# A change to a kernel

A Trainium2 kernel in raw Bass. Each change is traced through the code before it is run; then its result is given, and at the end why.

## The inputs

From the reference program:

~~~python
kernel_name = 'mk_gps_d1_gnn_r8_4760b7'
~~~

The reference program's inputs, by name, type and shape:

~~~text
x: float32 [6250, 256]
src: int32 [206250]
dst: int32 [206250]
L0_gnn_W: float32 [256, 256]
L0_gnn_b: float32 [256]
L0_gnn_a_src: float32 [4, 64]
L0_gnn_a_dst: float32 [4, 64]
L0_mix_Wqkv: float32 [768, 256]
L0_mix_ln1_g: float32 [256]
L0_mix_ln1_b: float32 [256]
L0_mix_W1: float32 [256, 256]
L0_mix_b1: float32 [256]
L0_mix_W2: float32 [256, 256]
L0_mix_b2: float32 [256]
L0_mix_ln2_g: float32 [256]
L0_mix_ln2_b: float32 [256]
L0_ffn_sW1: float32 [256, 256]
L0_ffn_sb1: float32 [256]
L0_ffn_sW2: float32 [256, 128]
L0_ffn_sb2: float32 [128]
L0_ffn_sW3: float32 [128, 256]
L0_ffn_sb3: float32 [256]
L0_ffn_eW1: float32 [4, 256, 128]
L0_ffn_eb1: float32 [4, 128]
L0_ffn_eW2: float32 [4, 128, 64]
L0_ffn_eb2: float32 [4, 64]
L0_ffn_eW3: float32 [4, 64, 256]
L0_ffn_eb3: float32 [4, 256]
L0_ffn_gW: float32 [256, 4]
L0_ffn_gb: float32 [4]
~~~

## The kernel

This version passes the check below. Parts that the changes do not touch are left out, as marked.

~~~python
import numpy as np
import concourse.bass as bass
from concourse import mybir
from contextlib import ExitStack
F32, BF16, I32, U16 = mybir.dt.float32, mybir.dt.bfloat16, mybir.dt.int32, mybir.dt.uint16
ALU = mybir.AluOpType
ACT = mybir.ActivationFunctionType
AX = mybir.AxisListType
ds = bass.ds
P = 128
N, C, H = 6250, 256, 4
HD = C // H
E_ALL = 206250
NB = -(-N // P)
TAIL = N - (NB - 1) * P
BATCH = 4
NBP = -(-NB // BATCH) * BATCH
ITERS = NBP // BATCH
TAIL_BATCH, LAST_BATCH = ITERS - 1, ITERS - 2
W4 = BATCH * P
NBK = NB + 1
TE = -(-E_ALL // P)
TE_LAST = E_ALL - (P - 1) * TE
SUB = 31
SUBS = (16, 15)
FIRST_UNITS, PART_UNITS = 2, 10
PARTS = (TE // SUB - FIRST_UNITS) // PART_UNITS
PART = PART_UNITS * SUB
G = 2
GR = G * P
GROUPS = 4
LOTS = 6
IT_MAX = -(-((E_ALL + NB * (GR - 1)) // GR) // (LOTS * GROUPS)) + 2 * ITERS
NG = (IT_MAX * LOTS + 4) * GROUPS
BLK_COLS = -(-NG // P)
LIST = (NG + 1) * GR
TB = C + H
NO_NODE = 200.0
NO_TARGET = NBP * P
TINY_SUM, BOUND_GAP, LOWER_BY, MAX_SWEEPS = 1e-20, 46.0, 40.0, 16000
EPS_LN, EPS_ATTN, SLOPE = 1e-5, 1e-6, 0.2
MH, MD = 8, 32
KVC = 132
SH1, SH2, EH1, EH2, NE = 256, 128, 128, 64, 4
BUCKETS_A_TURN = 10
assert NB - (ITERS - 1) * BATCH == 1
assert NBP - NB >= 2
assert TE == (FIRST_UNITS + PARTS * PART_UNITS) * SUB and sum(SUBS) == SUB
assert NBK % BUCKETS_A_TURN == 0 and NB <= NBK < P
def wait_freed(engine, semaphore, count):
    if not (isinstance(count, int) and count == 0):
        engine.wait_ge(semaphore, count)
def first_and_rest(engine, count, body):
    body(0)
    with engine.Fori(1, count) as it:
        body(it)
def stage_sort_and_mix(nc, A, sh):
    ctx = ExitStack()
    with ctx:
        sb = lambda name, shape, dt=F32: ctx.enter_context(nc.sbuf_tensor(name, shape, dt))
        sem = lambda name: ctx.enter_context(nc.semaphore(name))
        x = sb("x_all", [P, NBP, C])
        xn = sb("xn_all", [P, NBP, C])
        ident, iota_row, ones_row = sh["ident"], sh["iota_row"], sh["ones_row"]
        node_col = sh["node_col"]
        banks = [ctx.enter_context(nc.psum_tensor(f"bank1_{i}", [P, 512], F32)) for i in range(8)]
        pos = sb("pos", [P, TE], I32)
        payload = sb("payload", [P, TE, 2], I32)
        spare = xn[:, :, :].rearrange("p b c -> p (b c)")
        at = [0]
        def carve(words):
            at[0] += words
            return spare[:, at[0] - words:at[0]]
        src_i = carve(TE).bitcast(I32)
        dst_i = carve(TE).bitcast(I32)
        int_tmp = carve(TE).bitcast(I32)
        bucket = carve(TE // 2).bitcast(BF16)
        hit = [carve(TE // 2).bitcast(BF16) for i in range(2)]
        running = [carve(PART).bitcast(I32) for i in range(2)]
        places = carve(PART).bitcast(I32)
        pad_rows = carve(2 * (LIST // (2 * P))).rearrange("p (r w) -> p r w", w=2)
        grp_cmp = carve(BLK_COLS * (NB - 1))
        assert at[0] <= NBP * C
        counts = sb("counts", [P, NBK])
        totals = sb("totals", [P, NBK])
        grp_i = sb("grp_i", [P, NBK], I32)
        grp_end = sb("grp_end", [P, NBK])
        base = sb("base", [P, NBK])
        carry = sb("carry", [P, NBK])
        grp_no = sb("grp_no", [P, BLK_COLS])
        grp_blk = sb("grp_blk", [P, BLK_COLS])
        grp_blk_i = sb("grp_blk_i", [P, BLK_COLS], I32)
        it_cmp = sb("it_cmp", [P, ITERS, IT_MAX])
        it_end = sb("it_end", [P, ITERS + 1])
        it_least = sb("it_least", [P, ITERS])
        before = sb("before", [P, P])
        ones_sq = sb("ones_sq", [P, P])
        stage_pos = [sb(f"stage_pos{i}", [P, SUBS[i]], I32) for i in range(2)]
        stage_pay = [sb(f"stage_pay{i}", [P, SUBS[i], 2], I32) for i in range(2)]
        NW = 3 * C + 3 * C
        w_nat = sb("w_nat", [P, NW // P, C])
        wT = sb("wT", [P, 2, NW])
# ... lines 103 to 128 left out
        x1 = sb("x1", [P, BATCH, C])
        (s_pads_set, s_src, s_dst, s_x, s_w, s_misc, s_fill, s_filled, s_const) = map(sem, (
            "s_pads_set", "s_src", "s_dst", "s_x", "s_w", "s_misc", "s_fill", "s_filled", "s_const"))
        (s_counts, s_base, s_pos, s_staged0, s_staged1, s_scat0, s_scat1, s_blk, s_blkd, s_blkr) = map(sem, (
            "s_counts", "s_base", "s_pos", "s_staged0", "s_staged1", "s_scat0", "s_scat1", "s_blk", "s_blkd", "s_blkr"))
        (s_wtr, s_wtc, s_gw, s_gwc, s_kv0) = map(sem, ("s_wtr", "s_wtc", "s_gw", "s_gwc", "s_kv0"))
        (s_var, s_std, s_xn, s_tr, s_xT, s_g, s_wh, s_tab, s_kv, s_kmin, s_kexp, s_vc, s_kk, s_acc, s_nd) = map(sem, (
            "s_var", "s_std", "s_xn", "s_tr", "s_xT", "s_g", "s_wh", "s_tab", "s_kv", "s_kmin", "s_kexp", "s_vc",
# ... lines 137 to 139 left out
                            "s_x1", "s_tr3", "s_xT3", "s_h", "s_h1", "s_y2", "s_y2r"))
        s_dve, s_pool, s_xc, s_mixed, s_mout, s_zero_row = map(sem, (
            "s_dve", "s_pool", "s_xc", "s_mixed", "s_mout", "s_zero_row"))
        s_staged, s_scat = (s_staged0, s_staged1), (s_scat0, s_scat1)
        block = ctx.enter_context(nc.Block())
        @block.sync
        def _(sp):
            sp.wait_ge(s_pads_set, 4)
            for dst, src, s in ((src_i, A["src"], s_src), (dst_i, A["dst"], s_dst)):
                sp.dma_start(dst[0:P - 1, :], src[0:(P - 1) * TE].rearrange("(p t) -> p t", t=TE)).then_inc(s, 16)
                sp.dma_start(dst[P - 1:P, 0:TE_LAST],
                             src[(P - 1) * TE:E_ALL].rearrange("(p t) -> p t", p=1)).then_inc(s, 16)
            sp.dma_start(w_nat[:, 0:6, :], A["L0_mix_Wqkv"].rearrange("(a p) c -> p a c", p=P)).then_inc(s_w, 16)
            for i, name in enumerate(("L0_gnn_W", "L0_mix_W1", "L0_mix_W2")):
                sp.dma_start(w_nat[:, 6 + 2 * i:8 + 2 * i, :],
                             A[name].rearrange("(a p) c -> p a c", p=P)).then_inc(s_w, 16)
            for i, name in enumerate(("L0_gnn_a_dst", "L0_gnn_a_src")):
                for h in range(H):
                    sp.dma_start(a_mat[HD * (h % 2):HD * (h % 2) + HD, h // 2, H * i + h:H * i + h + 1],
                                 A[name][h, :].rearrange("(d a) -> d a", a=1)).then_inc(s_misc, 16)
            sp.dma_start(b_row[:, 0:C], A["L0_gnn_b"].rearrange("(a c) -> a c", a=1)).then_inc(s_misc, 16)
            sp.dma_start(b2_row[:, :], A["L0_mix_b2"].rearrange("(a c) -> a c", a=1)).then_inc(s_misc, 16)
            for dst, name in ((b_col, "L0_gnn_b"), (b1_col, "L0_mix_b1")):
                for a in range(2):
                    sp.dma_start(dst[:, a:a + 1],
                                 A[name][a * P:(a + 1) * P].rearrange("(p a) -> p a", a=1)).then_inc(s_misc, 16)
            for i, name in enumerate(("ln1_g", "ln1_b", "ln2_g", "ln2_b")):
                sp.dma_start(ln[:, i, :], A["L0_mix_" + name].partition_broadcast(P)).then_inc(s_misc, 16)
            sp.dma_start(x[:, 0:NB - 1, :],
                         A["x"][0:(NB - 1) * P, :].rearrange("(b p) c -> p b c", p=P)).then_inc(s_x, 16)
            sp.dma_start(x[0:TAIL, NB - 1, :], A["x"][(NB - 1) * P:N, :]).then_inc(s_x, 16)
            sp.dma_start(sh["table"][NO_TARGET:NO_TARGET + 1, :],
                         x[0:1, NB:NB + 2, :].rearrange("p b c -> p (b c)")[:, 0:TB]).then_inc(s_zero_row, 16)
            sp.wait_ge(s_fill, 2)
            for half in range(2):
                sp.dma_start(sh["list"][half * (LIST // 2):(half + 1) * (LIST // 2), :]
                             .rearrange("(p r) w -> p r w", p=P), pad_rows.bitcast(I32)).then_inc(s_filled, 16)
            def columns(it):
                first = 0
                for half, n in enumerate(SUBS):
                    wait_freed(sp, s_scat[half], it * (16 * n))
                    sp.dma_start(stage_pos[half][:, :], pos[:, ds(it * SUB + first, n)]).then_inc(s_staged[half], 16)
                    sp.dma_start(stage_pay[half][:, :, :], payload[:, ds(it * SUB + first, n), :])\
                        .then_inc(s_staged[half], 16)
                    first += n
            sp.wait_ge(s_pos, 1)
            first_and_rest(sp, FIRST_UNITS, columns)
            sp.wait_ge(s_blk, 1)
            sp.dma_start(sh["blk_dram"].rearrange("(p r) -> p r", r=BLK_COLS), grp_blk_i[:, :]).then_inc(s_blkd, 16)
            sp.wait_ge(s_blkd, 16)
            sp.dma_start(sh["blk"][0:1, :], sh["blk_dram"].rearrange("(a g) -> a g", a=1)).then_inc(s_blkr, 16)
            sp.wait_ge(s_blkr, 16)
            sp.wait_ge(s_zero_row, 16)
            for part in range(PARTS):
                sp.wait_ge(s_pos, part + 2)
                first = FIRST_UNITS + part * PART_UNITS
                with sp.Fori(first, first + PART_UNITS) as it:
                    columns(it)
        @block.gpsimd
        def _(pool):
            g = nc.gpsimd
            done = [0]
            def step(ins):
                done[0] += 1
                ins.then_inc(s_pool, 1)
                pool.wait_ge(s_pool, done[0])
            step(g.memset(ident[:, :], 0.0))
            step(g.affine_select(out=ident[:, :], in_=ident[:, :], compare_op=ALU.not_equal, fill=1.0, base=0,
                                 pattern=[[-1, P]], channel_multiplier=1))
            step(g.memset(ones_sq[:, :], 1.0))
            step(g.affine_select(out=before[:, :], in_=ones_sq[:, :], compare_op=ALU.is_gt, fill=0.0, base=0,
                                 pattern=[[1, P]], channel_multiplier=-1))
            step(g.iota(iota_row[:, :], [[1, P]], base=0, channel_multiplier=0, allow_small_or_imprecise_dtypes=True))
            step(g.iota(node_col[:, :], [[1, 1]], base=0, channel_multiplier=1, allow_small_or_imprecise_dtypes=True))
            step(g.iota(grp_no[:, :], [[1, BLK_COLS]], base=0, channel_multiplier=BLK_COLS,
                        allow_small_or_imprecise_dtypes=True))
            step(g.affine_select(out=tail_rows[:, :], in_=ones_sq[:, 0:1], compare_op=ALU.is_gt, fill=0.0, base=TAIL,
                                 pattern=[[0, 1]], channel_multiplier=-1))
            g.memset(ones_row[:, :], 1.0).then_inc(s_const, 1)
            g.memset(pad_rows[:, :, 0].bitcast(I32), NO_TARGET).then_inc(s_fill, 1)
            g.memset(pad_rows[:, :, 1], NO_NODE).then_inc(s_fill, 1)
            due = [pool.alloc_register(f"due_staged{half}") for half in range(2)]
            for half in range(2):
                pool.reg_mov(due[half], 32)
            pool.wait_ge(s_filled, 32)
            with pool.Fori(0, TE // SUB) as it:
                for half, n in enumerate(SUBS):
                    pool.wait_ge(s_staged[half], due[half])
                    pool.reg_add(due[half], due[half], 32)
                    for t in range(n):
                        g.indirect_dma_start(sh["list"], bass.IndirectOffsetOnAxis(ap=stage_pos[half][:, t:t + 1], axis=0),
                                             stage_pay[half][:, t, :], None).then_inc(s_scat[half], 16)
            for half, n in enumerate(SUBS):
                pool.wait_ge(s_scat[half], 16 * n * (TE // SUB))
        @block.vector
        def _(dve):
            v = nc.vector
            done = [0]
            def step(ins):
                done[0] += 1
                ins.then_inc(s_dve, 1)
                dve.wait_ge(s_dve, done[0])
            last_t = slice(TE_LAST, TE)
            v.memset(src_i[96:P, last_t], NB * P).then_inc(s_pads_set, 1)
            v.memset(dst_i[96:P, last_t], 0).then_inc(s_pads_set, 1)
            v.memset(a_mat[:, :, :], 0.0).then_inc(s_pads_set, 1)
            v.memset(x[:, NB - 1:NBP, :], 0.0).then_inc(s_pads_set, 1)
            dve.wait_ge(s_src, 32)
            step(v.tensor_scalar(int_tmp, src_i, 7, None, ALU.logical_shift_right))
            step(v.tensor_copy(bucket, int_tmp))
            dve.wait_ge(s_const, 1)
            with dve.Fori(0, NBK // BUCKETS_A_TURN) as turn:
                for i in range(BUCKETS_A_TURN):
                    b = turn * BUCKETS_A_TURN + i
                    if i >= 2:
                        dve.wait_ge(s_counts, b - 1)
                    v.tensor_scalar(hit[i % 2], bucket, iota_row[:, ds(b, 1)], 0.0, ALU.is_equal, ALU.add,
                                    accum_out=counts[:, ds(b, 1)]).then_inc(s_counts, 1)
                dve.wait_ge(s_counts, (turn + 1) * BUCKETS_A_TURN)
            step(v.tensor_scalar(int_tmp, src_i, P - 1, None, ALU.bitwise_and))
            step(v.tensor_copy(payload[:, :, 1].bitcast(F32), int_tmp))
            dve.wait_ge(s_dst, 32)
            step(v.tensor_copy(payload[:, :, 0], dst_i))
            dve.wait_ge(s_base, 1)
            step(v.tensor_scalar(totals[:, :], banks[7][:, 0:NBK], float(GR - 1), None, ALU.add))
            step(v.tensor_copy(grp_i[:, :], totals[:, :]))
            step(v.tensor_scalar(grp_i[:, :], grp_i[:, :], GR.bit_length() - 1, None, ALU.logical_shift_right))
            step(v.tensor_copy(totals[:, :], grp_i[:, :]))
            step(v.tensor_tensor_scan(grp_end[:, :], totals[:, :], totals[:, :], 0.0, ALU.add, ALU.bypass))
            step(v.tensor_copy(tail_groups[:, :], totals[:, NB - 1:NB]))
            step(v.tensor_scalar(grp_end[:, 0:NB - 1], grp_end[:, 0:NB - 1], tail_groups[:, 0:1], None, ALU.add))
            step(v.tensor_copy(grp_end[:, NB - 1:NB], tail_groups[:, :]))
            step(v.tensor_tensor(totals[:, :], grp_end[:, :], totals[:, :], ALU.subtract))
            step(v.memset(totals[:, NB:NBK], float(NG)))
            step(v.scalar_tensor_tensor(base[:, :], totals[:, :], float(GR), banks[7][:, 64:64 + NBK], ALU.mult, ALU.add))
            step(v.tensor_scalar(carry[:, :], base[:, :], -1.0, None, ALU.add))
            def part_places(first, width, number):
                def counted(ins):
                    done[0] += 1
                    ins.then_inc(s_dve, 1)
                with dve.Fori(0, NBK // BUCKETS_A_TURN) as turn:
                    done[0] = 0
                    dve.sem_clear(s_dve)
                    for pair in range(BUCKETS_A_TURN // 2):
                        buckets = [turn * BUCKETS_A_TURN + 2 * pair + i for i in range(2)]
                        so_far = 8 * pair
                        for i, b in enumerate(buckets):
                            if pair:
                                dve.wait_ge(s_dve, so_far - (0 if i else 3))
                            counted(v.tensor_scalar(hit[i][:, 0:width], bucket[:, ds(first, width)],
                                                    iota_row[:, ds(b, 1)], None, ALU.is_equal))
                        for i, b in enumerate(buckets):
                            dve.wait_ge(s_dve, so_far + 1 + i)
                            counted(v.tensor_tensor_scan(running[i][:, 0:width], hit[i][:, 0:width],
                                                         hit[i][:, 0:width], carry[:, ds(b, 1)],
                                                         ALU.add, ALU.bypass))
                        dve.wait_ge(s_dve, so_far + 3)
                        counted(v.copy_predicated(places[:, 0:width], hit[0][:, 0:width].bitcast(U16),
                                                  running[0][:, 0:width]))
                        counted(v.tensor_copy(carry[:, ds(buckets[0], 1)], running[0][:, width - 1:width]))
                        dve.wait_ge(s_dve, so_far + 4)
                        counted(v.tensor_copy(carry[:, ds(buckets[1], 1)], running[1][:, width - 1:width]))
                        dve.wait_ge(s_dve, so_far + 5)
                        counted(v.copy_predicated(places[:, 0:width], hit[1][:, 0:width].bitcast(U16),
                                                  running[1][:, 0:width]))
                    dve.wait_ge(s_dve, done[0])
                v.tensor_copy(pos[:, ds(first, width)], places[:, 0:width]).then_inc(s_pos, 1)
                dve.wait_ge(s_pos, number)
            part_places(0, FIRST_UNITS * SUB, 1)
            done[0] = 0
            dve.sem_clear(s_dve)
            ge = grp_cmp.rearrange("p (r b) -> p r b", b=NB - 1)
            step(v.tensor_tensor(ge, grp_no[:, :].unsqueeze(2).broadcast_to([P, BLK_COLS, NB - 1]),
                                 grp_end[:, 0:NB - 1].unsqueeze(1).broadcast_to([P, BLK_COLS, NB - 1]), ALU.is_ge))
# ... lines 314 to 316 left out
            step(v.tensor_tensor(grp_blk[:, :], grp_blk[:, :], grp_no[:, :], ALU.add))
            v.tensor_copy(grp_blk_i[:, :], grp_blk[:, :]).then_inc(s_blk, 1)
            for k in range(ITERS):
                last_block = BATCH * k - 1 if k else NB - 1
# ... lines 321 to 327 left out
            step(v.tensor_tensor_scan(it_cmp[:, :, 0], it_least[:, :], it_end[:, 1:ITERS + 1], 0.0, ALU.add, ALU.max))
            step(v.tensor_copy(it_end[:, 1:ITERS + 1], it_cmp[:, :, 0]))
            step(v.tensor_copy(sh["bounds"][:, :], it_end[0:1, :]))
            with dve.Fori(0, PARTS) as part:
                part_places(part * PART + FIRST_UNITS * SUB, PART, part + 2)
            done[0] = 0
            dve.sem_clear(s_dve)
            done[0] = 0
            dve.sem_clear(s_dve)
            step(v.memset(valid[:, :], 1.0))
# ... lines 338 to 342 left out
            dve.wait_ge(s_x, 32)
            dve.wait_ge(s_filled, 32)
            def one_turn(it):
                done[0] = 0
                dve.sem_clear(s_dve)
                for u in range(BATCH):
                    v.bn_stats(stats[:, u, :], x[:, ds(it * BATCH + u, 1), :].rearrange("p a c -> p (a c)"))\
                        .then_inc(s_dve, 1)
                done[0] += BATCH
                dve.wait_ge(s_dve, done[0])
                for u in range(BATCH):
                    v.bn_aggr(mv[:, u, :], stats[:, u, :]).then_inc(s_dve, 1)
                done[0] += BATCH
                dve.wait_ge(s_dve, done[0])
                v.tensor_scalar(inv[:, :], mv[:, :, 1], EPS_LN, None, ALU.add).then_inc(s_var, 1)
                dve.wait_ge(s_std, it + 1)
# ... lines 359 to 444 left out
        def _(act):
# ... lines 446 to 481 left out
            def one_turn(it):
                act.wait_ge(s_tr2, it + 1)
                for k in range(2):
                    last = s.copy(xT[:, k, :], banks[k][:, :])
                last.then_inc(s_xT2, 1)
                for m in range(2):
                    act.wait_ge(s_qmin, it * 2 + m + 1)
                    s.activation(q_min[:, m, :], q_min[:, m, :], ACT.Exp).then_inc(s_qexp, 1)
                act.wait_ge(s_var2, it * 2 + 1)
                s.activation(std[:, :], inv[:, :], ACT.Sqrt).then_inc(s_std2, 1)
                act.wait_ge(s_tr3, it + 1)
                for k in range(2):
                    last = s.copy(xT[:, k, :], banks[k][:, :])
                last.then_inc(s_xT3, 1)
                for m in range(2):
                    act.wait_ge(s_h, it * 2 + m + 1)
                    s.activation(qT[:, m, :], banks[2 + m][:, :], ACT.Gelu, bias=b1_col[:, m:m + 1]).then_inc(s_h1, 1)
                act.wait_ge(s_var2, it * 2 + 2)
                s.activation(std[:, :], inv[:, :], ACT.Sqrt).then_inc(s_std2, 1)
                if not isinstance(it, int):
                    mixed_out(it - 1)
# ... lines 503 to 508 left out
            mixed_out(ITERS - 1)
            act.wait_ge(s_mout, 16 * ITERS)
            act.wait_ge(s_tab, 16 * ITERS)
        @block.tensor
        def _(pe):
# ... lines 514 to 527 left out
            for o in range(2):
                last = t.matmul(banks[6][0:1, 16:24], b_col[:, o:o + 1], a_mat[:, o, :], start=o == 0, stop=o == 1)
            last.then_inc(s_gw, 1)
            pe.wait_ge(s_counts, NBK)
            t.matmul(banks[7][:, 0:NBK], ones_sq[:, :], counts[:, :], start=True, stop=True)
            t.matmul(banks[7][:, 64:64 + NBK], before[:, :], counts[:, :], start=True, stop=True).then_inc(s_base, 1)
            pe.wait_ge(s_gwc, 1)
            pe.wait_ge(s_kv0, 1)
            def one_turn(it):
# ... lines 537 to 542 left out
                for u in range(BATCH):
                    n = it * BATCH + u
                    wait_freed(pe, s_wh, it * BATCH + max(u - 1, 0))
                    for k in range(2):
                        t.matmul(banks[2 + u % 2][:, 0:C + 2 * H], xT[:, k, P * u:P * u + P], g_w[:, k, :],
                                 start=k == 0, stop=False)
                    t.matmul(banks[2 + u % 2][:, 0:C + 2 * H], ones_row[:, :], b_row[:, :], start=False, stop=True)\
                        .then_inc(s_g, 1)
                    wait_freed(pe, s_kk, it * BATCH + max(u - 1, 0))
                    wait_freed(pe, s_vc, it * BATCH + max(u - 1, 0))
                    for k in range(2):
                        last = t.matmul(banks[4 + u % 2][:, :], xT[:, k, P * u:P * u + P], wT[:, k, C:3 * C],
# ... lines 555 to 602 left out
def stage_edges_and_feed_forward(nc, A, sh):
    TILES = GROUPS * G
    QUAD = 4
    ctx = ExitStack()
    with ctx:
        sb = lambda name, shape, dt=F32: ctx.enter_context(nc.sbuf_tensor(name, shape, dt))
        sem = lambda name: ctx.enter_context(nc.semaphore(name))
        sems = lambda name, n: [sem(f"{name}{i}") for i in range(n)]
        banks = [ctx.enter_context(nc.psum_tensor(f"bank2_{i}", [P, 512], F32)) for i in range(8)]
        t8, ad, blk, bounds = sh["t8"], sh["ad"], sh["blk"], sh["bounds"]
        iota_row, node_col, ident = sh["iota_row"], sh["node_col"], sh["ident"]
# ... lines 614 to 644 left out
        s_dve = sem("s_dve2")
# ... lines 646 to 659 left out
        top = sb("top", [P, BATCH])
        gate = sb("gate", [P, BATCH, NE])
        gate_e = sb("gate_e", [P, BATCH, NE])
        cmp = sb("cmp", [P, BATCH, NE, NE])
        cmp2 = sb("cmp2", [P, BATCH, NE, NE])
        wgt = sb("wgt", [P, BATCH, NE])
        wT = sb("wT3", [NE + 1, W4])
        h2, he1, he2 = sb("h2", [P, W4]), sb("he1", [P, NE, W4]), sb("he2", [P, 2, W4])
# ... lines 668 to 678 left out
        def is_tail(batch):
            return isinstance(batch, int) and batch == TAIL_BATCH
# ... lines 681 to 781 left out
        def _(pool):
            g = nc.gpsimd
            pool.wait_ge(s_max, 2)
            g.partition_all_reduce(ad_top[:, :], ad_max[:, :], P, sh["RMAX"]).then_inc(s_top, 1)
            due = [pool.alloc_register(f"due_col{l}") for l in range(LOTS)]
            for l in range(LOTS):
                pool.reg_mov(due[l], 16)
            def gathers(it, l):
                wait_freed(pool, s_mul[l], it * GROUPS)
                pool.wait_ge(s_col[l], due[l])
                pool.reg_add(due[l], due[l], 16)
                for t in range(TILES):
                    g.indirect_dma_start(
                        gathered[:, l, t, :], None, sh["table"],
                        bass.IndirectOffsetOnAxis(ap=col[l][:, t // G, t % G, 0:1], axis=0)).then_inc(s_gath[l], 16)
            def sweep_gathers(group):
                take(pool, w_col, 16)
                for k in range(G):
                    g.indirect_dma_start(
                        sweep_rows[:, k, :], None, sh["table"],
                        bass.IndirectOffsetOnAxis(ap=sweep_col[:, k, 0:1], axis=0)).then_inc(w_rows, 16)
            gathers(0, 0)
            pool.wait_ge(s_plan, 1)
            collect(pool, sweep_gathers)
            for l in range(1, LOTS):
                gathers(0, l)
            g.memset(expert_rows[:, :], 1.0).then_inc(s_pool, 1)
            pool.wait_ge(s_pool, 1)
            g.affine_select(out=expert_rows[:, :], in_=expert_rows[:, :], compare_op=ALU.is_ge, fill=0.0, base=0,
                            pattern=[[1, NE * EH2]], channel_multiplier=-EH2).then_inc(s_pool, 1)
            pool.wait_ge(s_pool, 2)
            g.affine_select(out=expert_rows[:, :], in_=expert_rows[:, :], compare_op=ALU.is_gt, fill=0.0, base=EH2,
                            pattern=[[-1, NE * EH2]], channel_multiplier=EH2).then_inc(s_set, 1)
            g.memset(lower[:, :, :], 1.0).then_inc(s_pool, 1)
            pool.wait_ge(s_pool, 3)
            g.affine_select(out=lower[:, :, :], in_=lower[:, :, :], compare_op=ALU.is_gt, fill=0.0, base=0,
                            pattern=[[1, NE], [-1, NE]], channel_multiplier=0).then_inc(s_set, 1)
            end = pool.value_load(bounds[0:1, ITERS:ITERS + 1], min_val=2, max_val=IT_MAX - 1)
            with pool.Fori(1, end) as it:
                for l in range(LOTS):
                    gathers(it, l)
            with pool.Fori(end, pool.snap(end + 1)) as it:
                for l in range(2):
                    gathers(it, l)
# ... lines 826 to 1067 left out
        def _(dve):
            v = nc.vector
            done = [0]
            def step(ins):
                done[0] += 1
                ins.then_inc(s_dve, 1)
                dve.wait_ge(s_dve, done[0])
# ... lines 1075 to 1170 left out
            def piece(slot, it):
# ... lines 1172 to 1176 left out
                def step(ins):
                    ff_done[0] += 1
                    ins.then_inc(s_ff, 1)
                    dve.wait_ge(s_ff, turn * FF_STEPS + ff_done[0])
# ... lines 1181 to 1239 left out
                elif slot == 9:
                    for a in range(2):
                        dve.wait_ge(s_he2, turn * 2 + a + 1)
                        dve.wait_ge(s_wb, turn * 2 + a + 1)
                        v.tensor_tensor(he2[:, a, 0:w], he2[:, a, 0:w], (f0, f3)[a][:, 0:w], ALU.mult).then_inc(s_hw, 1)
                elif slot == PIECES - 1:
                    assert ff_done[0] == FF_STEPS
                    for u in range(n):
                        dve.wait_ge(s_o, before + u + 1)
                        v.tensor_tensor(xo[:, u, :], x[:, u, :], out_banks[u][:, 0:C], ALU.add).then_inc(s_x, 1)
            weigh(0, 0)
# ... lines 1251 to 1256 left out
PIECES = 2 * LOTS
FF_STEPS = 16
def graph_layer(nc, A):
    ctx = ExitStack()
    with ctx:
        sb = lambda name, shape, dt=F32: ctx.enter_context(nc.sbuf_tensor(name, shape, dt))
        sh = {
            "ident": sb("ident", [P, P]), "iota_row": sb("iota_row", [P, P]), "ones_row": sb("ones_row", [1, P]),
            "node_col": sb("node_col", [P, 1]),
            "t8": sb("t8", [P, NBP, 2 * H]),
            "ad": sb("ad", [P, NBP, H]),
            "blk": sb("blk", [1, P * BLK_COLS], I32),
            "bounds": sb("bounds", [1, ITERS + 1], I32),
            "table": nc.dram_tensor("table", (NBP * P + 1, TB), F32, kind="Internal").ap(),
            "mixed": nc.dram_tensor("mixed", (NBP * P, C), F32, kind="Internal").ap(),
            "edge_scores": nc.dram_tensor("edge_scores", (LIST, H), F32, kind="Internal").ap(),
            "list": nc.dram_tensor("edge_list", (LIST, 2), I32, kind="Internal").ap(),
            "blk_dram": nc.dram_tensor("blk_dram", (P * BLK_COLS,), I32, kind="Internal").ap(),
            "RMAX": bass.bass_isa.ReduceOp.max,
        }
        stage_sort_and_mix(nc, A, sh)
        stage_edges_and_feed_forward(nc, A, sh)
_INS = ["x", "src", "dst", "L0_gnn_W", "L0_gnn_b", "L0_gnn_a_src", "L0_gnn_a_dst", "L0_mix_Wqkv", "L0_mix_ln1_g",
# ... lines 1280 to 1282 left out
def kernel(**inputs):
# ... lines 1284 to 1287 left out
    for name in _INS:
        a = np.ascontiguousarray(inputs[name])
        arrays[f"in_{name}"] = a
        args[name] = nc.dram_tensor(f"in_{name}", a.shape, mybir.dt.from_np(a.dtype), kind="ExternalInput").ap()
    args["out"] = nc.dram_tensor("out", (N, C), F32, kind="ExternalOutput").ap()
# ... lines 1293 to 1296 left out
~~~

## The check

Each version is built for the chip and then run in the instruction-level simulator with its race detector on. The run must end, and the outputs must be finite and agree with the reference within bounds. A version can fail by a data race, a semaphore race, a deadlock, NaN or inf, wrong values, a read of memory that it has not written, or a refusal by the build. The simulator fills memory that was never written with NaN and refuses most reads of bytes that still belong to an earlier tile.

## Change 1, to the kernel above

~~~diff
--- before.py
+++ after.py
@@ -21,19 +21,21 @@
 NBK = NB + 1
 TE = -(-E_ALL // P)
 TE_LAST = E_ALL - (P - 1) * TE
-SUB = 31
-SUBS = (16, 15)
-FIRST_UNITS, PART_UNITS = 2, 10
-PARTS = (TE // SUB - FIRST_UNITS) // PART_UNITS
-PART = PART_UNITS * SUB
+Q = 8
+WINDOWS = (TE + (Q - 1) * NB) // Q
+SLOTS = 2048
+PAD_SLOTS = (Q - 1) * NB
+PART, PARTS = WINDOWS // 4, 4
+DEAD = 63
 G = 2
 GR = G * P
 GROUPS = 4
 LOTS = 6
-IT_MAX = -(-((E_ALL + NB * (GR - 1)) // GR) // (LOTS * GROUPS)) + 2 * ITERS
+IT_MAX = -(-((P * WINDOWS * Q + NB * (GR - 1)) // GR) // (LOTS * GROUPS)) + 2 * ITERS
 NG = (IT_MAX * LOTS + 4) * GROUPS
 BLK_COLS = -(-NG // P)
-LIST = (NG + 1) * GR
+LIST = NG * GR
+DEAD_WINDOWS = P * WINDOWS
 TB = C + H
 NO_NODE = 200.0
 NO_TARGET = NBP * P
@@ -42,11 +44,11 @@
 MH, MD = 8, 32
 KVC = 132
 SH1, SH2, EH1, EH2, NE = 256, 128, 128, 64, 4
-BUCKETS_A_TURN = 10
 assert NB - (ITERS - 1) * BATCH == 1
 assert NBP - NB >= 2
-assert TE == (FIRST_UNITS + PARTS * PART_UNITS) * SUB and sum(SUBS) == SUB
-assert NBK % BUCKETS_A_TURN == 0 and NB <= NBK < P
+assert TE + PAD_SLOTS <= SLOTS and WINDOWS == PART * PARTS and GR % Q == 0
+assert NO_TARGET == 52 * P and NB * P <= 1 << 13 and NO_TARGET < 1 << 13
+assert NB <= NBK < P
 def wait_freed(engine, semaphore, count):
     if not (isinstance(count, int) and count == 0):
         engine.wait_ge(semaphore, count)
@@ -64,8 +66,8 @@
         ident, iota_row, ones_row = sh["ident"], sh["iota_row"], sh["ones_row"]
         node_col = sh["node_col"]
         banks = [ctx.enter_context(nc.psum_tensor(f"bank1_{i}", [P, 512], F32)) for i in range(8)]
-        pos = sb("pos", [P, TE], I32)
-        payload = sb("payload", [P, TE, 2], I32)
+        pos = sb("pos", [P, WINDOWS], I32)
+        payload = sb("payload", [P, WINDOWS * Q, 2], I32)
         spare = xn[:, :, :].rearrange("p b c -> p (b c)")
         at = [0]
         def carve(words):
@@ -73,20 +75,27 @@
             return spare[:, at[0] - words:at[0]]
         src_i = carve(TE).bitcast(I32)
         dst_i = carve(TE).bitcast(I32)
-        int_tmp = carve(TE).bitcast(I32)
+        lookup = spare[:, 0:PART * NBK].rearrange("p (w b) -> p w b", b=NBK)
+        assert PART * NBK <= 2 * TE
         bucket = carve(TE // 2).bitcast(BF16)
-        hit = [carve(TE // 2).bitcast(BF16) for i in range(2)]
-        running = [carve(PART).bitcast(I32) for i in range(2)]
-        places = carve(PART).bitcast(I32)
+        keys = [carve(SLOTS) for i in range(2)]
+        int_tmp = keys[1][:, 0:TE].bitcast(I32)
+        hit = [keys[1][:, i * (TE // 2):(i + 1) * (TE // 2)].bitcast(BF16) for i in range(2)]
         pad_rows = carve(2 * (LIST // (2 * P))).rearrange("p (r w) -> p r w", w=2)
         grp_cmp = carve(BLK_COLS * (NB - 1))
         assert at[0] <= NBP * C
+        key_of = sb("key_of", [P, NB], I32)
+        lives = sb("lives", [P, NB, Q - 1], BF16)
+        win_i = sb("win_i", [P, WINDOWS], I32)
+        win_b = sb("win_b", [P, WINDOWS])
+        pos_f = sb("pos_f", [P, PART])
+        runs = sb("runs", [P, NB])
+        run_end = sb("run_end", [P, NB])
+        shift = sb("shift", [P, NBK])
         counts = sb("counts", [P, NBK])
         totals = sb("totals", [P, NBK])
         grp_i = sb("grp_i", [P, NBK], I32)
         grp_end = sb("grp_end", [P, NBK])
-        base = sb("base", [P, NBK])
-        carry = sb("carry", [P, NBK])
         grp_no = sb("grp_no", [P, BLK_COLS])
         grp_blk = sb("grp_blk", [P, BLK_COLS])
         grp_blk_i = sb("grp_blk_i", [P, BLK_COLS], I32)
@@ -95,8 +104,6 @@
         it_least = sb("it_least", [P, ITERS])
         before = sb("before", [P, P])
         ones_sq = sb("ones_sq", [P, P])
-        stage_pos = [sb(f"stage_pos{i}", [P, SUBS[i]], I32) for i in range(2)]
-        stage_pay = [sb(f"stage_pay{i}", [P, SUBS[i], 2], I32) for i in range(2)]
         NW = 3 * C + 3 * C
         w_nat = sb("w_nat", [P, NW // P, C])
         wT = sb("wT", [P, 2, NW])
@@ -129,8 +136,8 @@
         x1 = sb("x1", [P, BATCH, C])
         (s_pads_set, s_src, s_dst, s_x, s_w, s_misc, s_fill, s_filled, s_const) = map(sem, (
             "s_pads_set", "s_src", "s_dst", "s_x", "s_w", "s_misc", "s_fill", "s_filled", "s_const"))
-        (s_counts, s_base, s_pos, s_staged0, s_staged1, s_scat0, s_scat1, s_blk, s_blkd, s_blkr) = map(sem, (
-            "s_counts", "s_base", "s_pos", "s_staged0", "s_staged1", "s_scat0", "s_scat1", "s_blk", "s_blkd", "s_blkr"))
+        (s_counts, s_runs, s_base, s_pos, s_scat, s_blk, s_blkd, s_blkr) = map(sem, (
+            "s_counts", "s_runs", "s_base", "s_pos", "s_scat", "s_blk", "s_blkd", "s_blkr"))
         (s_wtr, s_wtc, s_gw, s_gwc, s_kv0) = map(sem, ("s_wtr", "s_wtc", "s_gw", "s_gwc", "s_kv0"))
         (s_var, s_std, s_xn, s_tr, s_xT, s_g, s_wh, s_tab, s_kv, s_kmin, s_kexp, s_vc, s_kk, s_acc, s_nd) = map(sem, (
             "s_var", "s_std", "s_xn", "s_tr", "s_xT", "s_g", "s_wh", "s_tab", "s_kv", "s_kmin", "s_kexp", "s_vc",
@@ -140,7 +147,6 @@
                             "s_x1", "s_tr3", "s_xT3", "s_h", "s_h1", "s_y2", "s_y2r"))
         s_dve, s_pool, s_xc, s_mixed, s_mout, s_zero_row = map(sem, (
             "s_dve", "s_pool", "s_xc", "s_mixed", "s_mout", "s_zero_row"))
-        s_staged, s_scat = (s_staged0, s_staged1), (s_scat0, s_scat1)
         block = ctx.enter_context(nc.Block())
         @block.sync
         def _(sp):
@@ -174,27 +180,12 @@
             for half in range(2):
                 sp.dma_start(sh["list"][half * (LIST // 2):(half + 1) * (LIST // 2), :]
                              .rearrange("(p r) w -> p r w", p=P), pad_rows.bitcast(I32)).then_inc(s_filled, 16)
-            def columns(it):
-                first = 0
-                for half, n in enumerate(SUBS):
-                    wait_freed(sp, s_scat[half], it * (16 * n))
-                    sp.dma_start(stage_pos[half][:, :], pos[:, ds(it * SUB + first, n)]).then_inc(s_staged[half], 16)
-                    sp.dma_start(stage_pay[half][:, :, :], payload[:, ds(it * SUB + first, n), :])\
-                        .then_inc(s_staged[half], 16)
-                    first += n
-            sp.wait_ge(s_pos, 1)
-            first_and_rest(sp, FIRST_UNITS, columns)
             sp.wait_ge(s_blk, 1)
             sp.dma_start(sh["blk_dram"].rearrange("(p r) -> p r", r=BLK_COLS), grp_blk_i[:, :]).then_inc(s_blkd, 16)
             sp.wait_ge(s_blkd, 16)
-            sp.dma_start(sh["blk"][0:1, :], sh["blk_dram"].rearrange("(a g) -> a g", a=1)).then_inc(s_blkr, 16)
+            sp.dma_start(sh["blk"][0:1, :], sh["blk_dram"][0:NG].rearrange("(a g) -> a g", a=1)).then_inc(s_blkr, 16)
             sp.wait_ge(s_blkr, 16)
             sp.wait_ge(s_zero_row, 16)
-            for part in range(PARTS):
-                sp.wait_ge(s_pos, part + 2)
-                first = FIRST_UNITS + part * PART_UNITS
-                with sp.Fori(first, first + PART_UNITS) as it:
-                    columns(it)
         @block.gpsimd
         def _(pool):
             g = nc.gpsimd
@@ -211,6 +202,7 @@
                                  pattern=[[1, P]], channel_multiplier=-1))
             step(g.iota(iota_row[:, :], [[1, P]], base=0, channel_multiplier=0, allow_small_or_imprecise_dtypes=True))
             step(g.iota(node_col[:, :], [[1, 1]], base=0, channel_multiplier=1, allow_small_or_imprecise_dtypes=True))
+            step(g.iota(key_of[:, :], [[1, NB]], base=0, channel_multiplier=0))
             step(g.iota(grp_no[:, :], [[1, BLK_COLS]], base=0, channel_multiplier=BLK_COLS,
                         allow_small_or_imprecise_dtypes=True))
             step(g.affine_select(out=tail_rows[:, :], in_=ones_sq[:, 0:1], compare_op=ALU.is_gt, fill=0.0, base=TAIL,
@@ -218,19 +210,16 @@
             g.memset(ones_row[:, :], 1.0).then_inc(s_const, 1)
             g.memset(pad_rows[:, :, 0].bitcast(I32), NO_TARGET).then_inc(s_fill, 1)
             g.memset(pad_rows[:, :, 1], NO_NODE).then_inc(s_fill, 1)
-            due = [pool.alloc_register(f"due_staged{half}") for half in range(2)]
-            for half in range(2):
-                pool.reg_mov(due[half], 32)
             pool.wait_ge(s_filled, 32)
-            with pool.Fori(0, TE // SUB) as it:
-                for half, n in enumerate(SUBS):
-                    pool.wait_ge(s_staged[half], due[half])
-                    pool.reg_add(due[half], due[half], 32)
-                    for t in range(n):
-                        g.indirect_dma_start(sh["list"], bass.IndirectOffsetOnAxis(ap=stage_pos[half][:, t:t + 1], axis=0),
-                                             stage_pay[half][:, t, :], None).then_inc(s_scat[half], 16)
-            for half, n in enumerate(SUBS):
-                pool.wait_ge(s_scat[half], 16 * n * (TE // SUB))
+            for w in range(WINDOWS):
+                if w % PART == 0:
+                    pool.wait_ge(s_pos, w // PART + 1)
+                if w % Q == 0 and w > 4 * Q:
+                    pool.wait_ge(s_scat, 16 * (w - 4 * Q))
+                g.indirect_dma_start(sh["windows"], bass.IndirectOffsetOnAxis(ap=pos[:, w:w + 1], axis=0),
+                                     payload[:, w * Q:w * Q + Q, :].rearrange("p e w -> p (e w)"), None)\
+                    .then_inc(s_scat, 16)
+            pool.wait_ge(s_scat, 16 * WINDOWS)
         @block.vector
         def _(dve):
             v = nc.vector
@@ -240,74 +229,98 @@
                 ins.then_inc(s_dve, 1)
                 dve.wait_ge(s_dve, done[0])
             last_t = slice(TE_LAST, TE)
-            v.memset(src_i[96:P, last_t], NB * P).then_inc(s_pads_set, 1)
-            v.memset(dst_i[96:P, last_t], 0).then_inc(s_pads_set, 1)
+            v.memset(src_i[96:P, last_t], DEAD * P).then_inc(s_pads_set, 1)
+            v.memset(dst_i[96:P, last_t], NO_TARGET).then_inc(s_pads_set, 1)
             v.memset(a_mat[:, :, :], 0.0).then_inc(s_pads_set, 1)
             v.memset(x[:, NB - 1:NBP, :], 0.0).then_inc(s_pads_set, 1)
             dve.wait_ge(s_src, 32)
             step(v.tensor_scalar(int_tmp, src_i, 7, None, ALU.logical_shift_right))
             step(v.tensor_copy(bucket, int_tmp))
             dve.wait_ge(s_const, 1)
-            with dve.Fori(0, NBK // BUCKETS_A_TURN) as turn:
-                for i in range(BUCKETS_A_TURN):
-                    b = turn * BUCKETS_A_TURN + i
-                    if i >= 2:
-                        dve.wait_ge(s_counts, b - 1)
-                    v.tensor_scalar(hit[i % 2], bucket, iota_row[:, ds(b, 1)], 0.0, ALU.is_equal, ALU.add,
-                                    accum_out=counts[:, ds(b, 1)]).then_inc(s_counts, 1)
-                dve.wait_ge(s_counts, (turn + 1) * BUCKETS_A_TURN)
-            step(v.tensor_scalar(int_tmp, src_i, P - 1, None, ALU.bitwise_and))
-            step(v.tensor_copy(payload[:, :, 1].bitcast(F32), int_tmp))
+            for b in range(NB):
+                if b >= 2:
+                    dve.wait_ge(s_counts, b - 1)
+                v.tensor_scalar(hit[b % 2], bucket, iota_row[:, b:b + 1], 0.0, ALU.is_equal, ALU.add,
+                                accum_out=counts[:, b:b + 1]).then_inc(s_counts, 1)
+            dve.wait_ge(s_counts, NB)
+            step(v.tensor_scalar(runs[:, :], counts[:, 0:NB], float(Q - 1), None, ALU.add))
+            step(v.tensor_copy(grp_i[:, 0:NB], runs[:, :]))
+            step(v.tensor_scalar(grp_i[:, 0:NB], grp_i[:, 0:NB], Q.bit_length() - 1, None, ALU.logical_shift_right))
+            v.tensor_copy(runs[:, :], grp_i[:, 0:NB]).then_inc(s_runs, 1)
+            dve.wait_ge(s_runs, 1)
+            step(v.scalar_tensor_tensor(counts[:, 0:NB], runs[:, :], float(Q), counts[:, 0:NB], ALU.mult, ALU.subtract))
+            step(v.tensor_tensor(lives[:, :, :], counts[:, 0:NB].unsqueeze(2).broadcast_to([P, NB, Q - 1]),
+                                 iota_row[:, 0:Q - 1].unsqueeze(1).broadcast_to([P, NB, Q - 1]), ALU.is_gt))
+            real, rest = keys[0][:, 0:TE].bitcast(I32), keys[0][:, TE:SLOTS].bitcast(I32)
+            step(v.memset(rest, DEAD))
+            for words in (rest, key_of[:, :]):
+                step(v.tensor_scalar(words, words, 1 << 9, 13, ALU.bitwise_or, ALU.logical_shift_left))
+                step(v.tensor_scalar(words, words, NO_TARGET >> 7, 7, ALU.bitwise_or, ALU.logical_shift_left))
+            step(v.copy_predicated(rest[:, 0:PAD_SLOTS].rearrange("p (b j) -> p b j", j=Q - 1),
+                                   lives[:, :, :].bitcast(U16),
+                                   key_of[:, :].unsqueeze(2).broadcast_to([P, NB, Q - 1])))
+            step(v.tensor_scalar(real, src_i, 1 << 16, 13, ALU.bitwise_or, ALU.logical_shift_left))
             dve.wait_ge(s_dst, 32)
-            step(v.tensor_copy(payload[:, :, 0], dst_i))
+            step(v.tensor_tensor(real, real, dst_i, ALU.bitwise_or))
+            now = 0
+            for log in range(1, SLOTS.bit_length()):
+                size = 1 << log
+                half = size // 2
+                while half:
+                    of, to = keys[now], keys[1 - now]
+                    if 2 * half == size:
+                        left = of.rearrange("p (n b) -> p n b", b=size)[:, :, 0:half]
+                        right = of.rearrange("p (n b) -> p n b", b=size)[:, :, size - 1:half - 1:-1]
+                    else:
+                        left = of.rearrange("p (n t d) -> p n t d", t=2, d=half)[:, :, 0, :]
+                        right = of.rearrange("p (n t d) -> p n t d", t=2, d=half)[:, :, 1, :]
+                    low = to.rearrange("p (n t d) -> p n t d", t=2, d=half)[:, :, 0, :]
+                    high = to.rearrange("p (n t d) -> p n t d", t=2, d=half)[:, :, 1, :]
+                    done[0] += 2
+                    v.tensor_tensor(low, left, right, ALU.min).then_inc(s_dve, 1)
+                    v.tensor_tensor(high, left, right, ALU.max).then_inc(s_dve, 1)
+                    dve.wait_ge(s_dve, done[0])
+                    now = 1 - now
+                    half //= 2
+            assert now == 0
+            entries = keys[0][:, 0:WINDOWS * Q].bitcast(I32)
+            other = keys[1][:, 0:WINDOWS * Q]
+            v.tensor_scalar(win_i[:, :], entries.rearrange("p (w e) -> p w e", e=Q)[:, :, 0], 20, DEAD,
+                            ALU.logical_shift_right, ALU.bitwise_and)
+            v.tensor_scalar(payload[:, :, 0], entries, (1 << 13) - 1, None, ALU.bitwise_and)
+            step(v.tensor_scalar(other.bitcast(I32), entries, 13, P - 1, ALU.logical_shift_right, ALU.bitwise_and))
+            v.tensor_copy(win_b[:, :], win_i[:, :])
+            step(v.tensor_copy(payload[:, :, 1].bitcast(F32), other.bitcast(I32)))
+            step(v.tensor_scalar(win_b[:, :], win_b[:, :], float(NB), None, ALU.min))
+            step(v.tensor_scalar(other, payload[:, :, 0], float(NO_TARGET), NO_NODE, ALU.is_ge, ALU.mult))
+            step(v.tensor_tensor(payload[:, :, 1].bitcast(F32), payload[:, :, 1].bitcast(F32), other, ALU.add))
             dve.wait_ge(s_base, 1)
-            step(v.tensor_scalar(totals[:, :], banks[7][:, 0:NBK], float(GR - 1), None, ALU.add))
-            step(v.tensor_copy(grp_i[:, :], totals[:, :]))
-            step(v.tensor_scalar(grp_i[:, :], grp_i[:, :], GR.bit_length() - 1, None, ALU.logical_shift_right))
-            step(v.tensor_copy(totals[:, :], grp_i[:, :]))
-            step(v.tensor_tensor_scan(grp_end[:, :], totals[:, :], totals[:, :], 0.0, ALU.add, ALU.bypass))
+            step(v.tensor_scalar(totals[:, 0:NB], banks[7][:, 0:NB], float(GR // Q - 1), None, ALU.add))
+            step(v.tensor_copy(grp_i[:, 0:NB], totals[:, 0:NB]))
+            step(v.tensor_scalar(grp_i[:, 0:NB], grp_i[:, 0:NB], (GR // Q).bit_length() - 1, None,
+                                 ALU.logical_shift_right))
+            step(v.tensor_copy(totals[:, 0:NB], grp_i[:, 0:NB]))
+            step(v.tensor_tensor_scan(grp_end[:, 0:NB], totals[:, 0:NB], totals[:, 0:NB], 0.0, ALU.add, ALU.bypass))
             step(v.tensor_copy(tail_groups[:, :], totals[:, NB - 1:NB]))
             step(v.tensor_scalar(grp_end[:, 0:NB - 1], grp_end[:, 0:NB - 1], tail_groups[:, 0:1], None, ALU.add))
             step(v.tensor_copy(grp_end[:, NB - 1:NB], tail_groups[:, :]))
-            step(v.tensor_tensor(totals[:, :], grp_end[:, :], totals[:, :], ALU.subtract))
-            step(v.memset(totals[:, NB:NBK], float(NG)))
-            step(v.scalar_tensor_tensor(base[:, :], totals[:, :], float(GR), banks[7][:, 64:64 + NBK], ALU.mult, ALU.add))
-            step(v.tensor_scalar(carry[:, :], base[:, :], -1.0, None, ALU.add))
-            def part_places(first, width, number):
-                def counted(ins):
-                    done[0] += 1
-                    ins.then_inc(s_dve, 1)
-                with dve.Fori(0, NBK // BUCKETS_A_TURN) as turn:
-                    done[0] = 0
-                    dve.sem_clear(s_dve)
-                    for pair in range(BUCKETS_A_TURN // 2):
-                        buckets = [turn * BUCKETS_A_TURN + 2 * pair + i for i in range(2)]
-                        so_far = 8 * pair
-                        for i, b in enumerate(buckets):
-                            if pair:
-                                dve.wait_ge(s_dve, so_far - (0 if i else 3))
-                            counted(v.tensor_scalar(hit[i][:, 0:width], bucket[:, ds(first, width)],
-                                                    iota_row[:, ds(b, 1)], None, ALU.is_equal))
-                        for i, b in enumerate(buckets):
-                            dve.wait_ge(s_dve, so_far + 1 + i)
-                            counted(v.tensor_tensor_scan(running[i][:, 0:width], hit[i][:, 0:width],
-                                                         hit[i][:, 0:width], carry[:, ds(b, 1)],
-                                                         ALU.add, ALU.bypass))
-                        dve.wait_ge(s_dve, so_far + 3)
-                        counted(v.copy_predicated(places[:, 0:width], hit[0][:, 0:width].bitcast(U16),
-                                                  running[0][:, 0:width]))
-                        counted(v.tensor_copy(carry[:, ds(buckets[0], 1)], running[0][:, width - 1:width]))
-                        dve.wait_ge(s_dve, so_far + 4)
-                        counted(v.tensor_copy(carry[:, ds(buckets[1], 1)], running[1][:, width - 1:width]))
-                        dve.wait_ge(s_dve, so_far + 5)
-                        counted(v.copy_predicated(places[:, 0:width], hit[1][:, 0:width].bitcast(U16),
-                                                  running[1][:, 0:width]))
-                    dve.wait_ge(s_dve, done[0])
-                v.tensor_copy(pos[:, ds(first, width)], places[:, 0:width]).then_inc(s_pos, 1)
-                dve.wait_ge(s_pos, number)
-            part_places(0, FIRST_UNITS * SUB, 1)
-            done[0] = 0
-            dve.sem_clear(s_dve)
+            step(v.tensor_tensor(totals[:, 0:NB], grp_end[:, 0:NB], totals[:, 0:NB], ALU.subtract))
+            step(v.scalar_tensor_tensor(shift[:, 0:NB], totals[:, 0:NB], float(GR // Q), banks[7][:, 64:64 + NB],
+                                        ALU.mult, ALU.add))
+            step(v.tensor_tensor_scan(run_end[:, :], runs[:, :], runs[:, :], 0.0, ALU.add, ALU.bypass))
+            step(v.tensor_tensor(run_end[:, :], run_end[:, :], runs[:, :], ALU.subtract))
+            step(v.tensor_tensor(shift[:, 0:NB], shift[:, 0:NB], run_end[:, :], ALU.subtract))
+            step(v.tensor_scalar(shift[:, NB:NBK], node_col[:, :], float(WINDOWS), float(LIST // Q), ALU.mult, ALU.add))
+            for part in range(PARTS):
+                mine = slice(part * PART, (part + 1) * PART)
+                step(v.tensor_tensor(lookup, win_b[:, mine].unsqueeze(2).broadcast_to([P, PART, NBK]),
+                                     iota_row[:, 0:NBK].unsqueeze(1).broadcast_to([P, PART, NBK]), ALU.is_equal))
+                step(v.tensor_tensor(lookup, lookup, shift[:, :].unsqueeze(1).broadcast_to([P, PART, NBK]), ALU.mult))
+                step(v.tensor_reduce(pos_f[:, :], lookup, AX.X, ALU.add))
+                step(v.scalar_tensor_tensor(pos_f[:, :], pos_f[:, :], float(part * PART), iota_row[:, 0:PART],
+                                            ALU.add, ALU.add))
+                v.tensor_copy(pos[:, mine], pos_f[:, :]).then_inc(s_pos, 1)
+                dve.wait_ge(s_pos, part + 1)
             ge = grp_cmp.rearrange("p (r b) -> p r b", b=NB - 1)
             step(v.tensor_tensor(ge, grp_no[:, :].unsqueeze(2).broadcast_to([P, BLK_COLS, NB - 1]),
                                  grp_end[:, 0:NB - 1].unsqueeze(1).broadcast_to([P, BLK_COLS, NB - 1]), ALU.is_ge))
@@ -328,10 +341,6 @@
             step(v.tensor_tensor_scan(it_cmp[:, :, 0], it_least[:, :], it_end[:, 1:ITERS + 1], 0.0, ALU.add, ALU.max))
             step(v.tensor_copy(it_end[:, 1:ITERS + 1], it_cmp[:, :, 0]))
             step(v.tensor_copy(sh["bounds"][:, :], it_end[0:1, :]))
-            with dve.Fori(0, PARTS) as part:
-                part_places(part * PART + FIRST_UNITS * SUB, PART, part + 2)
-            done[0] = 0
-            dve.sem_clear(s_dve)
             done[0] = 0
             dve.sem_clear(s_dve)
             step(v.memset(valid[:, :], 1.0))
@@ -528,9 +537,9 @@
             for o in range(2):
                 last = t.matmul(banks[6][0:1, 16:24], b_col[:, o:o + 1], a_mat[:, o, :], start=o == 0, stop=o == 1)
             last.then_inc(s_gw, 1)
-            pe.wait_ge(s_counts, NBK)
-            t.matmul(banks[7][:, 0:NBK], ones_sq[:, :], counts[:, :], start=True, stop=True)
-            t.matmul(banks[7][:, 64:64 + NBK], before[:, :], counts[:, :], start=True, stop=True).then_inc(s_base, 1)
+            pe.wait_ge(s_runs, 1)
+            t.matmul(banks[7][:, 0:NB], ones_sq[:, :], runs[:, :], start=True, stop=True)
+            t.matmul(banks[7][:, 64:64 + NB], before[:, :], runs[:, :], start=True, stop=True).then_inc(s_base, 1)
             pe.wait_ge(s_gwc, 1)
             pe.wait_ge(s_kv0, 1)
             def one_turn(it):
@@ -660,8 +669,8 @@
         top = sb("top", [P, BATCH])
         gate = sb("gate", [P, BATCH, NE])
         gate_e = sb("gate_e", [P, BATCH, NE])
-        cmp = sb("cmp", [P, BATCH, NE, NE])
-        cmp2 = sb("cmp2", [P, BATCH, NE, NE])
+        cmp, cmp2 = (ad[:, :, :].rearrange("p b h -> p (b h)")[:, i * BATCH * NE * NE:(i + 1) * BATCH * NE * NE]
+                     .rearrange("p (b e f) -> p b e f", e=NE, f=NE) for i in range(2))
         wgt = sb("wgt", [P, BATCH, NE])
         wT = sb("wT3", [NE + 1, W4])
         h2, he1, he2 = sb("h2", [P, W4]), sb("he1", [P, NE, W4]), sb("he2", [P, 2, W4])
@@ -1260,17 +1269,19 @@
     ctx = ExitStack()
     with ctx:
         sb = lambda name, shape, dt=F32: ctx.enter_context(nc.sbuf_tensor(name, shape, dt))
+        edge_list = nc.dram_tensor("edge_list", ((LIST + DEAD_WINDOWS * Q) * 2,), I32, kind="Internal").ap()
         sh = {
             "ident": sb("ident", [P, P]), "iota_row": sb("iota_row", [P, P]), "ones_row": sb("ones_row", [1, P]),
             "node_col": sb("node_col", [P, 1]),
             "t8": sb("t8", [P, NBP, 2 * H]),
             "ad": sb("ad", [P, NBP, H]),
-            "blk": sb("blk", [1, P * BLK_COLS], I32),
+            "blk": sb("blk", [1, NG], I32),
             "bounds": sb("bounds", [1, ITERS + 1], I32),
             "table": nc.dram_tensor("table", (NBP * P + 1, TB), F32, kind="Internal").ap(),
             "mixed": nc.dram_tensor("mixed", (NBP * P, C), F32, kind="Internal").ap(),
             "edge_scores": nc.dram_tensor("edge_scores", (LIST, H), F32, kind="Internal").ap(),
-            "list": nc.dram_tensor("edge_list", (LIST, 2), I32, kind="Internal").ap(),
+            "list": edge_list[0:LIST * 2].rearrange("(e w) -> e w", w=2),
+            "windows": edge_list.rearrange("(q e) -> q e", e=2 * Q),
             "blk_dram": nc.dram_tensor("blk_dram", (P * BLK_COLS,), I32, kind="Internal").ap(),
             "RMAX": bass.bass_isa.ReduceOp.max,
         }
~~~

### Trace

**Step 1: hunks in order.**
- Constants: N=6250 gives NB=49, NBP=52, NBK=50, TE=1612, TE_LAST=1526. New values are Q=8, WINDOWS=1955//8=244, PAD_SLOTS=343, PART=61, PARTS=4, IT_MAX=69 (was 62), NG=1672 (was 1504), BLK_COLS=14, LIST=428032.
- Stage 1 buffers: `pos` and `payload` resized; `keys`, `lookup`, `hit`, `int_tmp` carved from `xn`; `key_of`, `lives`, `win_i`, `win_b`, `pos_f`, `runs`, `run_end`, `shift` added; `stage_*`, `base`, `carry` removed.
- Semaphores: `s_runs` and one `s_scat` replace the staged pairs.
- SP: column staging removed; the `blk` load takes NG words.
- Pool: `key_of` iota; 244 scatters of 64-byte windows.
- DVE: a sort network replaces `part_places`.
- PE: `runs` replaces `counts`, bank 7.
- Stage 2: `cmp` and `cmp2` alias `ad`.
- DRAM: flat `edge_list` with two views.

**Step 2: space and aliases in `xn`.** The carves are 1612+1612+806+4096+3344+672 = 12142 words, at most 13312. `lookup` needs 61·50=3050 words, inside the 3224 of `src_i` and `dst_i`. Their last reads are the two `real` steps, both awaited before `lookup` is written. `int_tmp` lies under `hit`; its reader `step(v.tensor_copy(bucket, int_tmp))` is awaited first. Outside `xn`, `pos` shrinks 5472 B and `payload` grows 2720 B. New tiles add about 3.7 KB, removed ones give back 772 B, and `it_cmp`, the group rows and `blk` add 932 B. Net growth is about 1.1 KB. In stage 2, `blk` adds 544 B and 512 B are saved. The totals cannot be formed from the printed lines.

**Step 3: counts and runs.** Does the count loop reuse `hit` too early? At b=2 the wait is `s_counts` ≥1, meaning b=0 has finished; at b=48 it is ≥47, covering b=46. Then `dve.wait_ge(s_counts, NB)`. `runs` is (count+7)>>3. PE waits `s_runs` 1 and reads only `runs`, so the later in-place rewrite of `counts` does not touch its operand. `iota_row` and `key_of` are finished before `s_const`, because every Pool `step` waits. This closes.

**Step 4: are the keys ordered as floats?** A real key is `(src | 1<<16) << 13 | dst`: bit 29, bucket in 20..25, node in 13..19, destination below 13. Bit 29 makes the fp32 exponent field at least 64, and everything stays below 2^30, so keys are positive normal floats whose order is integer order. A pad key is ((b|512)<<13 | 52)<<7, i.e. bit 29, bucket b, node 0, dst 6656 = NO_TARGET. Bitwise work goes through I32 views, raw bits as the Trainium skill's page on DVE scalar operands and raw-bit mode states. `lives` is `8*runs-count > j` for j=0..6, so exactly the deficit is enabled, and its bf16 1.0 is a non-zero U16 mask.

**Step 5: the network.** For size 2 the right operand is index 1 alone (`1:0:-1`); for 8 it is 7..4; for 2048 it is 2047..1024. The high half is stored without reversal, which leaves a bitonic run that the half-cleaners still sort. There are 1+…+11=66 stages, even, so `assert now == 0` holds. Both instructions of a stage read `of` and write disjoint parts of `to`, and `dve.wait_ge(s_dve, done[0])` precedes the next stage. Step −1 is a pattern that the VectorE page counts among those VectorE takes; whether the builder's slicing accepts it, the Trainium skill does not say.

**Step 6: after the sort.** Live entries fill at most 244 windows, since the sum of ceil(c/8) is at most 1955//8. `entries` therefore loses only dead slots. `win_i` and `payload[:, :, 0]` carry no increment; does the third instruction's increment cover them? DVE is a strict FIFO per the PSUM page, and the step waits for the last of the three. The same shape covers `win_b`. Pads get node 0+200, with destination NO_TARGET, matching `pad_rows`. Dead real slots get the same. Closed.

**Step 7: positions.** Totals in bank 7 are +31, >>5, giving groups of 32 windows. Position is group start·32 + windows in earlier partitions − windows of earlier buckets here + w. Dead windows use 53504+244p+w, at most 84735, in a tensor of 84736 rows. `shift[:, NB]` is written, so the multiply by zero meets finite data. Lines 314–316 and 321–327 are left out.

**Step 8: scatter.** Waits on `s_pos` come at w=0, 61, 122, 183 for 1 to 4. `payload` was finished by awaited steps before the first `s_pos` increment. `s_filled` 32 precedes the first scatter, so list filling is ordered. Indices are unique within a DMA. The end wait is 16·244=3904, the full total. Removing the SP staging removes its waits too, yet nothing now rewrites `pos` or `payload` during the scatters.

**Step 9: the throttle.** At w=40, `pool.wait_ge(s_scat, 128)` runs with 40 DMAs issued; at w=240 it asks 3328. Could different DMAs' increments meet it? The DMA page warns that intermediate values on a shared semaphore do not tell which transfer landed. Here no buffer is reused on the strength of that wait; it only limits outstanding descriptors, and data readiness rests on 3904. An ambiguity complaint from the detector remains possible, since the earlier printed Pool waits were whole-set waits. All 244 DMAs are on one Pool queue.

**Step 10: `cmp` in `ad`.** `cmp` takes words 0..63 and `cmp2` 64..127 of 208. The printed use on Pool reads `ad_max`, not `ad`. Lines that read `ad` (in 1075–1170) are left out, so an overlap with a later reader cannot be shown.

**Step 11: the `s_dve` clear and `blk`.** The remaining `sem_clear(s_dve)` follows an awaited step, so no increment is outstanding. `blk` has 1672 words, all loaded from `blk_dram[0:NG]`, whose 1792 words are written first under `s_blkd`.

**Step 12: weighing.** No certain fault emerges. The riskiest new access is the window scatter into `edge_list`, closed by `pool.wait_ge(s_scat, 16 * WINDOWS)` and the `s_filled` wait. Remaining doubts are the partial `s_scat` waits, then the alias of `ad`, then the reversed slice. A pass is the likeliest forecast.

Verdict before the run: it passes the check (chance of passing: 70 in 100).

### Result

The version failed with a semaphore race.

~~~text
SemaphoreRace: Pool (I-240) waits for semaphore $113 s_scat >= 128, which can be met by Pool (I-120) (incremented it to 16), Pool (I-123) (incremented it to 32), Pool (I-126) (incremented it to 48), Pool (I-129) (incremented it to 64), Pool (I-132) (incremented it to 80), Pool (I-135) (incremented it to 96), Pool (I-138) (incremented it to 112), Pool (I-141) (incremented it to 128) and also by Pool (I-216) (incremented it to 528), Pool (I-219) (incremented it to 544), Pool (I-222) (incremented it to 560), Pool (I-225) (incremented it to 576), Pool (I-228) (incremented it to 592), Pool (I-231) (incremented it to 608), Pool (I-234) (incremented it to 624), Pool (I-237) (incremented it to 640): on hardware the wait may pass after either.
~~~

## Trying a fix

Step 9 found the ambiguity but judged it harmless. I-120 to I-141 are windows 0 to 7, the 128 that I-240 wants at w=40; I-216 to I-237 are windows 32 to 39, also in flight. Each in-flight batch of eight needs its own semaphore, waited on in full before reuse.

~~~diff
--- before.py
+++ after.py
@@ -137,6 +137,7 @@
         (s_pads_set, s_src, s_dst, s_x, s_w, s_misc, s_fill, s_filled, s_const) = map(sem, (
             "s_pads_set", "s_src", "s_dst", "s_x", "s_w", "s_misc", "s_fill", "s_filled", "s_const"))
-        (s_counts, s_runs, s_base, s_pos, s_scat, s_blk, s_blkd, s_blkr) = map(sem, (
-            "s_counts", "s_runs", "s_base", "s_pos", "s_scat", "s_blk", "s_blkd", "s_blkr"))
+        (s_counts, s_runs, s_base, s_pos, s_blk, s_blkd, s_blkr) = map(sem, (
+            "s_counts", "s_runs", "s_base", "s_pos", "s_blk", "s_blkd", "s_blkr"))
+        s_scat = [sem(f"s_scat{i}") for i in range(5)]
         (s_wtr, s_wtc, s_gw, s_gwc, s_kv0) = map(sem, ("s_wtr", "s_wtc", "s_gw", "s_gwc", "s_kv0"))
         (s_var, s_std, s_xn, s_tr, s_xT, s_g, s_wh, s_tab, s_kv, s_kmin, s_kexp, s_vc, s_kk, s_acc, s_nd) = map(sem, (
@@ -215,10 +216,12 @@
                 if w % PART == 0:
                     pool.wait_ge(s_pos, w // PART + 1)
-                if w % Q == 0 and w > 4 * Q:
-                    pool.wait_ge(s_scat, 16 * (w - 4 * Q))
+                turn, lane = divmod(w // Q, len(s_scat))
+                if w % Q == 0 and turn:
+                    pool.wait_ge(s_scat[lane], 16 * Q * turn)
                 g.indirect_dma_start(sh["windows"], bass.IndirectOffsetOnAxis(ap=pos[:, w:w + 1], axis=0),
                                      payload[:, w * Q:w * Q + Q, :].rearrange("p e w -> p (e w)"), None)\
-                    .then_inc(s_scat, 16)
-            pool.wait_ge(s_scat, 16 * WINDOWS)
+                    .then_inc(s_scat[lane], 16)
+            for i in range(len(s_scat)):
+                pool.wait_ge(s_scat[i], 16 * sum(w // Q % len(s_scat) == i for w in range(WINDOWS)))
         @block.vector
         def _(dve):
~~~

At w=40 the wait now counts every increment issued on its semaphore, and later ones there are ordered after it. The limit of 40 outstanding DMAs stays. The closing counts are 832 and four times 768, which is 3904 in all. Four more semaphores are the small new cost. The alias of `cmp` and `cmp2` in `ad`, with its readers left out, is the likeliest hidden fault. Chance of passing: 79 in 100.

The patched version passed the check.

The pass confirms the cause and cures the fault: each wait now asks for all that its lane has been given. It was not run on a chip. The limit of 40 stays; the cost is four semaphores. "Each in-flight batch of eight needs its own semaphore" is too strong: on one semaphore, `16 * w` would also count everything issued, at the price of overlap. The suspected `ad` alias brought no failure.

## Why change 1 failed

A wait for a count is safe when each uncounted increment is ordered after the wait, or after the increments it counted. The check's message states the ambiguity, and the DMA page warns of shared counts. Before, `wait_freed(sp, s_scat[half], it * (16 * n))` asked a whole total, since Pool waited for staging.

On a chip the data would probably be unharmed: no buffer is reused after the throttle, and `pool.wait_ge(s_scat, 16 * WINDOWS)` asks the full 3904; not run.

The trace in hindsight. Step 9 went wrong in its weighing. It cited the DMA page's warning, set it aside because "no buffer is reused on the strength of that wait", and left only that "An ambiguity complaint from the detector remains possible". That answers whether data is harmed; the check also fails a wait that different increments can meet, whatever the wait guards. The step's own numbers, 128 asked with 40 DMAs issued, showed a partial wait, and the one Pool queue that it named does not order the uncounted increments after the counted ones, since a DMA's packets may be spread over several engines and nothing is ordered across engines, so step 12 should have forecast a failure.

Step 6's conclusion stands, though the queue order that it cites is not by itself completion. That order together with the step's wait for the last instruction carries it. Those lines remain in the patched version, which passed.

To carry over. When several increments share one semaphore, as under a rolling limit on DMAs, compare each wait's value with the sum of all increments there that are not ordered after the wait; a smaller value that different increments can meet fails this check, even if the wait only throttles, unless the uncounted increments are ordered after the counted ones.
